# A change to a kernel

A Trainium2 kernel in Tile for eight cores. Each change is traced through the code before it is run; then its result is given, and at the end why.

## The inputs

From the reference program:

~~~python
kernel_name = 'mk_seq_preln_d1_jaxref_r4_a5176c'
~~~

The reference program's inputs, by name, type and shape, before any split over the cores:

~~~text
L0_attn_x: bfloat16 [8, 512, 256]
L0_attn_qw: bfloat16 [256, 256]
L0_attn_qb: bfloat16 [256]
L0_attn_kw: bfloat16 [256, 256]
L0_attn_vw: bfloat16 [256, 256]
L0_attn_vb: bfloat16 [256]
L0_attn_ow: bfloat16 [256, 256]
L0_attn_ob: bfloat16 [256]
L0_attn_lna_w: bfloat16 [256]
L0_attn_lnb_w: bfloat16 [256]
L0_attn_lnc_w: bfloat16 [16]
L0_attn_lnd_w: bfloat16 [16]
L0_attn_lqw: bfloat16 [16, 16]
L0_attn_lqb: bfloat16 [16]
L0_attn_lkw: bfloat16 [16, 16]
L0_attn_lkb: bfloat16 [16]
L0_attn_lvw: bfloat16 [16, 16]
L0_attn_lvb: bfloat16 [16]
L0_ffn_router_weight: bfloat16 [32, 256]
L0_ffn_router_bias: bfloat16 [32]
L0_ffn_gate_w: bfloat16 [32, 128, 256]
L0_ffn_up_w: bfloat16 [32, 128, 256]
L0_ffn_down_w: bfloat16 [32, 256, 128]
L0_ffn_shared_gate_w: bfloat16 [256, 256]
L0_ffn_shared_up_w: bfloat16 [256, 256]
L0_ffn_shared_down_w: bfloat16 [256, 256]
~~~

## The kernel

This version passes the check below.

~~~python
from concourse import mybir
import concourse.bass as bass
BF = mybir.dt.bfloat16
F32 = mybir.dt.float32
ALU = mybir.AluOpType
ACTF = mybir.ActivationFunctionType
AX = mybir.AxisListType
EPS = 1e-5
def input_shard_spec():
    c8 = ("core_a", "core_b", "hbm")
    return {n: (c8, None, None) for n in ("L0_attn_x", "L0_ffn_gate_w", "L0_ffn_up_w", "L0_ffn_down_w")}
def kernel(tc, ins, outs):
    nc = tc.nc
    V, S, G, T, SP = nc.vector, nc.scalar, nc.gpsimd, nc.tensor, nc.sync
    I = {k.replace("L0_", ""): v for k, v in ins.items()}
    out = outs[0]
    x = I["attn_x"][0]
    groups = [list(range(8))]
    from contextlib import ExitStack
    with ExitStack() as es:
        cp = es.enter_context(tc.tile_pool(name="const", bufs=1))
        wk = es.enter_context(tc.tile_pool(name="work", bufs=1))
        fp = es.enter_context(tc.tile_pool(name="ffn", bufs=5))
        ps = es.enter_context(tc.tile_pool(name="psum", bufs=3, space=bass.MemoryType.PSUM))
        ps3 = es.enter_context(tc.tile_pool(name="psum3", bufs=2, space=bass.MemoryType.PSUM))
        ps1 = es.enter_context(tc.tile_pool(name="psum1", bufs=1, space=bass.MemoryType.PSUM))
        cnt = [0]
        def ct(shape, dt=F32, pool=cp):
            cnt[0] += 1
            return pool.tile(shape, dt, name=f"t{cnt[0]}", tag=f"t{cnt[0]}")
        def psg():
            return ps3.tile([128, 512], F32, name="psg", tag="g")
        def psw():
            return ps1.tile([128, 512], F32, name="psw", tag="w")
        turn = [0]
        def psgb():
            turn[0] += 1
            if turn[0] % 3 == 0:
                return ps1.tile([128, 1024], BF, name="pswb", tag="w")
            return ps3.tile([128, 1024], BF, name="psgb", tag="g")
        def psm():
            return ps.tile([128, 512], F32, name="psm", tag="m")
        def psmb():
            return ps.tile([128, 1024], BF, name="psmb", tag="m")
        I32 = mybir.dt.int32
        ET = mybir.EngineType
        obr = ct([128, 256], BF)
        SP.dma_start(out=obr[:], in_=I["attn_ob"][:].partition_broadcast(128))
        xs = ct([128, 4, 256], BF)
        SP.dma_start(out=xs[:], in_=x.rearrange("(j p) h -> p j h", p=128))
        gn, un, dn = ct([128, 4, 256], BF), ct([128, 4, 256], BF), ct([128, 4, 256], BF)
        SP.dma_start(out=gn[:], in_=I["ffn_gate_w"].rearrange("e i h -> i e h"))
        SP.dma_start(out=un[:], in_=I["ffn_up_w"].rearrange("e i h -> i e h"))
        SP.dma_start(out=dn[:].rearrange("p e (a i) -> p e a i", a=2), in_=I["ffn_down_w"].rearrange("e (p a) i -> p e a i", a=2))
        xa = ct([16, 256], BF)
        S.dma_start(out=xa[:], in_=x[0:16, :])
        rwn = ct([32, 256], BF)
        S.dma_start(out=rwn[:], in_=I["ffn_router_weight"][:, :])
        rbr = ct([128, 32], BF)
        S.dma_start(out=rbr[:], in_=I["ffn_router_bias"][:].partition_broadcast(128))
        nat = {}
        def lnat(n, eng):
            t = ct([128, 2, 256], BF)
            eng.dma_start(out=t[:], in_=I[n].rearrange("(k p) c -> p k c", p=128))
            nat[n] = t
        for n in ("attn_qw", "attn_kw", "attn_vw", "attn_ow", "ffn_shared_gate_w", "ffn_shared_up_w", "ffn_shared_down_w"):
            lnat(n, SP)
        ident = ct([128, 128], BF)
        G.memset(ident[:], 0.0)
        G.affine_select(out=ident[:], in_=ident[:], compare_op=ALU.not_equal, fill=1.0, base=0,
                        pattern=[[-1, 128]], channel_multiplier=1)
        l3 = ct([16, 53], BF)
        for i, n in enumerate(("lqw", "lkw", "lvw")):
            G.dma_start(out=l3[:, i * 16:(i + 1) * 16], in_=I["attn_" + n][:, :])
        for i, n in enumerate(("lqb", "lkb", "lvb", "lnc_w", "lnd_w")):
            G.dma_start(out=l3[:, 48 + i:49 + i], in_=I["attn_" + n][:].unsqueeze(1))
        vr = ct([4, 256], BF)
        for i, n in enumerate(("attn_lna_w", "attn_lnb_w", "attn_qb", "attn_vb")):
            G.dma_start(out=vr[i:i + 1, :], in_=I[n][:].unsqueeze(0))
        mask4 = ct([64, 4], BF)
        G.memset(mask4[:], 1.0)
        G.affine_select(out=mask4[:], in_=mask4[:], compare_op=ALU.is_ge, fill=0.0, base=0,
                        pattern=[[-16, 4]], channel_multiplier=1)
        G.affine_select(out=mask4[:], in_=mask4[:], compare_op=ALU.is_ge, fill=0.0, base=15,
                        pattern=[[16, 4]], channel_multiplier=-1)
        bones = ct([64, 4], BF)
        V.tensor_scalar(bones[:], mask4[:], 1.0 / 16, None, op0=ALU.mult)
        ones = ct([128, 128], BF)
        V.memset(ones[:], 1.0)
        mhalf = ct([128, 4], F32)
        V.memset(mhalf[:], -0.5)
        cmat = ct([64, 4, 16], BF)
        V.scalar_tensor_tensor(
            cmat[:], mask4[:].unsqueeze(2).to_broadcast([64, 4, 16]), -1.0 / 16,
            ident[0:64, 0:64].rearrange("p (h d) -> p h d", h=4), op0=ALU.mult, op1=ALU.add)
        rep = ct([16, 4, 16], BF)
        V.tensor_copy(rep[:], ident[0:16, 0:16].unsqueeze(1).to_broadcast([16, 4, 16]))
        dsel = ct([64, 16], F32)
        V.tensor_reduce(dsel[:], ident[0:64, 0:64].rearrange("p (h d) -> p d h", h=4), axis=AX.X, op=ALU.max)
        id2 = ct([16, 2, 16], BF)
        V.tensor_copy(id2[:], ident[0:16, 0:16].unsqueeze(1).to_broadcast([16, 2, 16]))
        ones16 = ct([16, 128], F32)
        V.memset(ones16[:], 1.0)
        tri = ct([128, 4, 4], F32)
        V.memset(tri[:], 0.0)
        for g_ in range(1, 4):
            V.memset(tri[:, g_, 0:g_], 1.0)
        qT = ct([64, 4, 32], F32)
        V.memset(qT[:], 0.0)
        qTb = ct([64, 4, 32], BF)
        V.memset(qTb[:], 0.0)
        kTb = ct([64, 4, 32], BF)
        V.memset(kTb[:], 0.0)
        msk4 = mask4[:].unsqueeze(2).to_broadcast([64, 4, 16])
        cm = cmat[:].rearrange("p h d -> p (h d)")
        id64 = ident[0:64, 0:64]
        def rsq(dst, src):
            n = src.shape[-1]
            G.tensor_tensor(dst, src, mhalf[0:src.shape[0], 0:n], op=ALU.pow)
        iof = ct([32, 32], F32)
        G.iota(iof[:], pattern=[[1, 32]], base=0, channel_multiplier=0, allow_small_or_imprecise_dtypes=True)
        ones_f = ct([32, 1], F32)
        V.memset(ones_f[:], 1.0)
        same = ct([32, 8, 2, 2], BF)
        G.affine_select(out=same[:].rearrange("p c g b -> p (c g b)"), in_=ones[0:32, 0:32], compare_op=ALU.is_gt, fill=0.0, base=0,
                        pattern=[[1, 32]], channel_multiplier=-1)
        gsel = ct([32, 2], BF)
        idr = ident[0:32, 0:32].rearrange("p (c g b) -> p g c b", c=8, g=2)
        with nc.allow_low_precision(reason="0/1 sums"):
            for g_ in range(2):
                V.tensor_reduce(gsel[:, g_:g_ + 1], idr[:, g_], axis=AX.XY, op=ALU.max)
        g16 = ct([32, 1], F32)
        V.tensor_scalar(g16[:], gsel[:, 1:2], 16.0, None, op0=ALU.mult)
        for g_ in range(2):
            V.tensor_scalar(same[:, :, g_, :], same[:, :, g_, :], gsel[:, g_:g_ + 1], None, op0=ALU.mult)
        cidx = ct([32, 1], BF)
        ioe = ct([32, 16], F32)
        G.iota(ioe[:], pattern=[[1, 16]], base=0, channel_multiplier=0, allow_small_or_imprecise_dtypes=True)
        ide = ct([32, 8, 2], F32)
        V.tensor_tensor(ide[:], idr[:, 0], idr[:, 1], op=ALU.add)
        V.tensor_tensor(ide[:].rearrange("p c b -> p (c b)"), ide[:].rearrange("p c b -> p (c b)"), ioe[:], op=ALU.mult)
        with nc.allow_low_precision(reason="integers below 16"):
            V.tensor_reduce(cidx[:], ide[:].rearrange("p c b -> p (c b)"), axis=AX.X, op=ALU.add)
        wall = [ct([128, 8, 1536], BF) for _ in range(2)]
        dall = ct([16, 8], F32)
        every = [ct([128, 8, 512], BF) for _ in range(2)]
        cc = es.enter_context(tc.collective(replica_groups=groups, shared_outs=[w_[:] for w_ in wall] + [dall[:]] + [e_[:] for e_ in every], sems=5))
        def gather(i, dst, src, pat="R p f -> S p R f"):
            inc = cc.remote_dma_broadcast_einops(dst[:], src[:], remote_sem=cc.sems[i], repeat=pat)
            cc.wait_inc(cc.sems[i], inc, acquire=[dst[:]])
        def own_stream():
            for q in range(2):
                mine = ct([128, 2, 768], BF)
                for b in range(2):
                    p_ = psgb()
                    for m, src in enumerate((gn, un, dn)):
                        for k in range(2):
                            T.transpose(p_[:, m * 256 + k * 128:m * 256 + (k + 1) * 128], src[:, 2 * q + b, k * 128:(k + 1) * 128], ident[:])
                    S.copy(mine[:, b, 0:512], p_[:, 0:512])
                    (S.copy if (q, b) != (0, 1) else V.tensor_copy)(mine[:, b, 512:768].rearrange("p (q a) -> p a q", a=2), p_[:, 512:768].rearrange("p (a q) -> p a q", a=2))
                    yield 0.75
                gather(q, wall[q], mine[:].rearrange("p b f -> p (b f)"))
        def route(lg, P, J, res):
            t_ = lambda shape, dt=F32: ct(shape, dt)
            th = t_([P, J, 32])
            S.activation(th[:], lg, ACTF.Tanh, scale=0.5)
            yield 0.45
            sf = t_([P, J, 4, 8])
            V.scalar_tensor_tensor(sf[:].rearrange("p j g e -> p j (g e)"), th[:], 0.5, rb5[0:P].unsqueeze(1).to_broadcast([P, J, 32]),
                                   op0=ALU.mult, op1=ALU.add)
            s = t_([P, J, 32])
            G.tensor_scalar(s[:], th[:], 0.5, 0.5, op0=ALU.mult, op1=ALU.add)
            yield 0.3
            m8 = t_([P, J, 4, 8])
            for j in range(J):
                for g_ in range(4):
                    V.max(m8[:, j, g_, :], sf[:, j, g_, :])
            yield 0.1 + 0.31 * J
            gs = t_([P, J, 4])
            V.tensor_tensor(gs[:], m8[:, :, :, 0], m8[:, :, :, 1], op=ALU.add)
            yield 0.25
            sh = [P, J, 4, 4]
            a_g = gs[:].unsqueeze(3).to_broadcast(sh)
            b_g = gs[:].unsqueeze(2).to_broadcast(sh)
            gt, eq = t_(sh), t_(sh)
            V.tensor_tensor(eq[:], b_g, a_g, op=ALU.is_equal)
            V.tensor_tensor(gt[:], b_g, a_g, op=ALU.is_gt)
            V.tensor_tensor(eq[:], eq[:], tri[0:P].unsqueeze(1).to_broadcast(sh), op=ALU.mult)
            yield 0.6
            V.tensor_tensor(gt[:], gt[:], eq[:], op=ALU.add)
            yield 0.25
            rk_ = t_([P, J, 4])
            V.tensor_reduce(rk_[:], gt[:], axis=AX.X, op=ALU.add)
            yield 0.25
            tm = t_([P, J, 36])
            V.memset(tm[:, :, 32:36], -1e30)
            V.scalar_tensor_tensor(tm[:, :, 0:32].rearrange("p j (g e) -> p j g e", g=4), rk_[:].unsqueeze(3).to_broadcast([P, J, 4, 8]), 1.5, sf[:],
                                   op0=ALU.is_lt, op1=ALU.mult)
            yield 0.25
            v8 = t_([P, J, 8])
            for j in range(J):
                V.max(v8[:, j, :], tm[:, j, 0:32])
            yield 0.15 + 0.1 * J
            V.memset(v8[:, :, 4:8], -1e30)
            yield 0.15
            tr = t_([P, J, 36])
            for j in range(J):
                V.match_replace(tr[:, j, :], v8[:, j, :], tm[:, j, :], 1e30)
            yield 0.15 + 0.1 * J
            ws = t_([P, J])
            if J == 1:
                V.scalar_tensor_tensor(s[:], tr[:, :, 0:32], 1e29, s[:], op0=ALU.is_ge, op1=ALU.mult, accum_out=ws[:])
            else:
                V.scalar_tensor_tensor(s[:], tr[:, :, 0:32], 1e29, s[:], op0=ALU.is_ge, op1=ALU.mult)
                yield 0.3
                V.tensor_reduce(ws[:], s[:], axis=AX.X, op=ALU.add)
            yield 0.3
            V.tensor_scalar(ws[:], ws[:], 1e-20, None, op0=ALU.add)
            yield 0.2
            V.reciprocal(ws[:], ws[:])
            yield 0.2
            w = t_([P, J, 32], BF)
            V.scalar_tensor_tensor(w[:], s[:], 2.5, ws[:].unsqueeze(2).to_broadcast([P, J, 32]), op0=ALU.mult, op1=ALU.mult)
            res["w"] = w
            yield 0.25
        rwT = ct([128, 2, 32], BF)
        xT = ct([128, 2, 512], BF)
        xn = ct([128, 4, 256], BF)
        xnT = [ct([128, 2, 256], BF) for _ in range(2)]
        obc = ct([128, 2], BF)
        cols = ct([128, 2, 4], BF)
        cols4 = ct([64, 4, 4], BF)
        lna, lnb = cols[:, :, 0], cols[:, :, 1]
        qb4, vb4 = cols4[:, :, 2], cols4[:, :, 3]
        act, actf, OH = ct([32, 1], BF), ct([32, 1], F32), ct([32, 32], BF)
        row = ct([1, 40], I32)
        rowN = ct([1, 64], I32)
        wTa = ct([32, 16], BF)
        wdr = nc.dram_tensor("wdr_slots", [32, 512], BF, kind="Internal")
        wb = [ct([128, 8, 256], BF) for _ in range(4)]
        wsl = ct([32, 512], BF)
        acc = [ps1.tile([128, 2, 256], F32, name=f"acc{b}", tag=f"acc{b}") for b in range(2)]
        obr2 = ct([1, 2, 256], BF)
        rb5 = ct([128, 32], F32)
        nat_t = {n: ct([128, 2, 256], BF) for n in nat}
        owT = ct([64, 4, 256], BF)
        def tr_nat(n, q):
            p_ = psgb()
            for ko in range(2):
                for k in range(2):
                    T.transpose(p_[:, k * 256 + ko * 128:k * 256 + (ko + 1) * 128], nat[n][:, ko, k * 128:(k + 1) * 128], ident[:])
            q(nat_t[n][:].rearrange("p k o -> p (k o)"), p_[:, 0:512])
        def main_stream():
            for b in (1, 0):
                av = acc[b][:].rearrange("p j h -> p (j h)")
                T.matmul(av, lhsT=ident[:], rhs=xs[:, 2 * b:2 * b + 2, :].rearrange("p j h -> p (j h)"), start=True, stop=False, skip_group_check=True)
                T.matmul(av, lhsT=ones[0:1, :], rhs=obr[0:1, :].unsqueeze(1).to_broadcast([1, 2, 256]), start=False, stop=False, skip_group_check=True)
            for k in range(2):
                xp = psgb()
                for j in range(4):
                    T.transpose(xp[:, j * 128:(j + 1) * 128], xs[:, j, k * 128:(k + 1) * 128], ident[:])
                S.copy(xT[:, k, :], xp[:, 0:512])
            rwp = psmb()
            for k in range(2):
                T.transpose(rwp[:, k * 32:(k + 1) * 32], rwn[:, k * 128:(k + 1) * 128], ident[0:32, 0:32])
            for k in range(2):
                T.transpose(rwp[:, 128 + k * 128:256 + k * 128], obr[:, k * 128:(k + 1) * 128], ident[:])
            mv4 = ct([128, 4, 2])
            sts = [ct([128, 6]) for _ in range(4)]
            for j in (2, 3, 0, 1):
                V.bn_stats(sts[j][:], acc[j // 2][:, j % 2, :])
            for j in (2, 3, 0, 1):
                V.bn_aggr(mv4[:, j, :], sts[j][:])
            yield 1.2
            V.tensor_copy(rwT[:].rearrange("p k e -> p (k e)"), rwp[:, 0:64])
            V.tensor_copy(obc[:], rwp[:, 128:384].rearrange("p (k o) -> p k o", k=2)[:, :, 0])
            v4 = ct([128, 4])
            V.tensor_scalar(v4[:], mv4[:, :, 1], EPS, None, op0=ALU.add)
            r4 = ct([128, 4])
            rsq(r4[:], v4[:])
            V.tensor_scalar(rb5[:], rbr[:], 0.5, None, op0=ALU.add)
            yield 0.6
            lgp = psm()
            for j in range(4):
                for k in range(2):
                    T.matmul(lgp[:, j * 32:(j + 1) * 32], lhsT=xT[:, k, j * 128:(j + 1) * 128], rhs=rwT[:, k, :], start=(k == 0), stop=False)
                for k in range(2):
                    T.matmul(lgp[:, j * 32:(j + 1) * 32], lhsT=obc[:, k:k + 1].to_broadcast([128, 128]), rhs=rwT[:, k, :], start=False, stop=(k == 1))
            for k in range(2):
                T.matmul(lgp[:, 128:160], lhsT=ones[:], rhs=rwT[:, k, :], start=(k == 0), stop=(k == 1))
            yield 0.8
            lg = ct([128, 4, 32])
            b432 = [128, 4, 32]
            V.tensor_tensor(lg[:], mv4[:, :, 0:1].to_broadcast(b432), lgp[:, 128:160].unsqueeze(1).to_broadcast(b432), op=ALU.mult)
            yield 0.3
            V.tensor_tensor(lg[:], lgp[:, 0:128].rearrange("p (j e) -> p j e", j=4), lg[:], op=ALU.subtract)
            yield 0.3
            V.tensor_tensor(lg[:], lg[:], r4[:].unsqueeze(2).to_broadcast(b432), op=ALU.mult)
            yield 0.3
            res = {}
            nmr = ct([128, 4])
            V.scalar_tensor_tensor(nmr[:], mv4[:, :, 0], -1.0, r4[:], op0=ALU.mult, op1=ALU.mult)
            def norm_stream():
                for b in (1, 0):
                    for j in (2 * b, 2 * b + 1):
                        S.activation(xn[:, j, :], acc[b][:, j % 2, :], ACTF.Identity, scale=r4[:, j:j + 1], bias=nmr[:, j:j + 1])
                    yield 1.2
                    xp = psgb()
                    for k in range(2):
                        for j in range(2):
                            T.transpose(xp[:, k * 256 + j * 128:k * 256 + (j + 1) * 128], xn[:, 2 * b + j, k * 128:(k + 1) * 128], ident[:])
                    yield 0.5
                    S.copy(xnT[b][:].rearrange("p k t -> p (k t)"), xp[:, 0:512])
                    yield 0.5
            spawn(0.8, norm_stream())
            yield from route(lg[:], 128, 4, res)
            w4 = res["w"]
            p_ = psmb()
            for j in range(4):
                T.transpose(p_[0:32, j * 128:(j + 1) * 128], w4[:, j, :], ident[:])
            wTm = ct([32, 512], BF)
            S.copy(wTm[:], p_[0:32, 0:512])
            yield 0.5
            actm = ct([32, 1], F32)
            V.tensor_reduce(actm[:], p_[0:32, 16:512], axis=AX.X, op=ALU.max)
            yield 0.7
            V.tensor_scalar(act[:], actm[:], 0.0, None, op0=ALU.is_gt)
            V.tensor_scalar(actf[:], actm[:], 0.0, None, op0=ALU.is_gt)
            yield 0.3
            lp_ = psm()
            T.matmul(lp_[0:32, 0:1], lhsT=same[:].rearrange("p c g b -> p (c g b)"), rhs=act[:], start=True, stop=True)
            yield 0.2
            rkc = ct([32, 1], F32)
            V.tensor_tensor(rkc[:], lp_[0:32, 0:1], g16[:], op=ALU.add)
            yield 0.2
            V.tensor_scalar(OH[:], iof[:], rkc[:, 0:1], actf[:, 0:1], op0=ALU.is_equal, op1=ALU.mult)
            yield 0.35
            wsp = psm()
            T.matmul(wsp[0:32, :], lhsT=OH[:], rhs=wTm[:], start=True, stop=True)
            lq_ = psm()
            T.matmul(lq_[0:1, 0:32], lhsT=cidx[:], rhs=OH[:], start=True, stop=True)
            T.matmul(lq_[0:1, 32:34], lhsT=act[:], rhs=gsel[:], start=True, stop=True)
            yield 0.4
            S.copy(wsl[:], wsp[0:32, :])
            V.tensor_scalar(row[:, 0:32], lq_[0:1, 0:32], 768.0, None, op0=ALU.mult)
            V.tensor_copy(row[:, 32:34], lq_[0:1, 32:34])
            SP.dma_start(out=wdr[:, :], in_=wsl[:])
            for c in (0, 2, 1, 3):
                SP.dma_start(out=wb[c][:], in_=wdr[c * 8:(c + 1) * 8, 0:256].partition_broadcast(128))
            yield 0.5
        def diff_stream(o_it):
            df = ct([64, 4, 16], F32)
            V.tensor_tensor(df[:], o_it[1][:], o_it[0][:], op=ALU.subtract)
            yield 0.27
            da = ct([64, 1], F32)
            V.tensor_reduce(da[:], df[:].rearrange("p j t -> p (j t)"), axis=AX.X, op=ALU.add, apply_absolute_value=True)
            yield 0.3
            dp = psm()
            T.matmul(dp[0:16, 0:1], lhsT=dsel[:], rhs=da[:], start=True, stop=True)
            yield 0.4
            dm = ct([16, 1], F32)
            V.tensor_copy(dm[:], dp[0:16, 0:1])
            yield 0.2
            gather(2, dall, dm, "R p f -> S p (R f)")
        brk = ct([128, 1], F32)
        def break_stream():
            dtp = psm()
            T.matmul(dtp[:, 0:8], lhsT=ones16[:], rhs=dall[:], start=True, stop=True)
            yield 0.4
            tot = ct([128, 1], F32)
            V.tensor_reduce(tot[:], dtp[:, 0:8], axis=AX.X, op=ALU.add)
            yield 0.2
            V.tensor_scalar(tot[:], tot[:], 1.0 / (8 * 16 * 512 * 16), None, op0=ALU.mult)
            yield 0.2
            rhsv = ct([128, 1], F32)
            V.tensor_scalar(rhsv[:], tot[:], 0.1, 0.01, op0=ALU.mult, op1=ALU.add)
            yield 0.2
            V.tensor_tensor(brk[:], tot[:], rhsv[:], op=ALU.is_lt)
            yield 0.2
        def attn_stream():
            colp = psmb()
            for k in range(2):
                T.transpose(colp[:, k * 4:k * 4 + 4], vr[:, k * 128:(k + 1) * 128], ident[0:4, 0:4])
            for j in range(4):
                T.transpose(colp[0:64, 8 + j * 4:12 + j * 4], vr[:, j * 64:(j + 1) * 64], ident[0:4, 0:4])
            yield 0.3
            V.tensor_copy(cols[:].rearrange("p k c -> p (k c)"), colp[:, 0:8])
            V.tensor_copy(cols4[:].rearrange("p k c -> p (k c)"), colp[0:64, 8:24])
            rp = psm()
            T.matmul(rp[0:64, 0:53], lhsT=rep[:].rearrange("p h d -> p (h d)"), rhs=l3[:], start=True, stop=True)
            st = ct([16, 6])
            V.bn_stats(st[:], xa[:])
            yield 0.5
            mv = ct([16, 2])
            V.bn_aggr(mv[:], st[:])
            lrep = ct([64, 53], F32)
            V.tensor_copy(lrep[:], rp[0:64, 0:53])
            yield 0.25
            va = ct([16, 1])
            V.tensor_scalar(va[:], mv[:, 1:2], 1.0 + EPS, EPS * EPS, op0=ALU.mult, op1=ALU.add)
            ra = ct([16, 1])
            rsq(ra[:], va[:])
            lcols = ct([64, 5], BF)
            V.tensor_copy(lcols[:], lrep[:, 48:53])
            bdn = []
            for i in range(3):
                t = ct([64, 4, 16], BF)
                V.tensor_tensor(t[:], lrep[:, i * 16:(i + 1) * 16].unsqueeze(1).to_broadcast([64, 4, 16]), msk4, op=ALU.mult)
                bdn.append(t)
            lcd = ct([64, 1], F32)
            V.scalar_tensor_tensor(lcd[:], lrep[:, 51:52], 0.25, lrep[:, 52:53], op0=ALU.mult, op1=ALU.mult)
            yield 1.2
            y2 = ct([16, 256], BF)
            V.tensor_scalar(y2[:], xa[:], mv[:, 0:1], ra[:, 0:1], op0=ALU.subtract, op1=ALU.mult)
            lcdm = ct([64, 64], BF)
            V.tensor_scalar(lcdm[:], id64, lcd[:, 0:1], None, op0=ALU.mult)
            bp = psm()
            bflat = [t[:].rearrange("p h d -> p (h d)") for t in bdn]
            T.matmul(bp[0:64, 0:64], lhsT=bflat[0], rhs=cm, start=True, stop=True)
            T.matmul(bp[0:64, 64:128], lhsT=bflat[1], rhs=cm, start=True, stop=True)
            T.matmul(bp[0:64, 128:192], lhsT=bflat[2], rhs=id64, start=True, stop=True)
            T.matmul(bp[0:64, 192:193], lhsT=cm, rhs=lcols[:, 0:1], start=True, stop=True)
            yield 0.3
            bd = ct([64, 192], BF)
            V.tensor_copy(bd[:], bp[0:64, 0:192])
            lqbc = ct([64, 1], F32)
            V.tensor_copy(lqbc[:], bp[0:64, 192:193])
            BDq, BDk, BDv = bd[:, 0:64], bd[:, 64:128], bd[:, 128:192]
            yp = psmb()
            for k in range(2):
                T.transpose(yp[:, k * 16:(k + 1) * 16], y2[:, k * 128:(k + 1) * 128], ident[0:16, 0:16])
            lwp = psm()
            T.matmul(lwp[:, 0:64], lhsT=ones[0:64, :], rhs=lcdm[:], start=True, stop=True)
            yield 0.3
            ypv = yp[:, 0:32].rearrange("p (k t) -> p k t", k=2)
            qaT = ct([128, 2, 16], BF)
            V.tensor_tensor(qaT[:], ypv, lna.unsqueeze(2).to_broadcast([128, 2, 16]), op=ALU.mult)
            kbT = ct([128, 2, 16], BF)
            V.tensor_tensor(kbT[:], ypv, lnb.unsqueeze(2).to_broadcast([128, 2, 16]), op=ALU.mult)
            lwr = ct([128, 64], F32)
            V.tensor_copy(lwr[:], lwp[:, 0:64])
            yield 0.4
            qkv = psm()
            for i, (n, src) in enumerate((("kw", kbT), ("qw", qaT), ("vw", kbT))):
                for j in range(4):
                    for k in range(2):
                        T.matmul(qkv[0:64, i * 64 + j * 16:i * 64 + (j + 1) * 16], lhsT=nat_t["attn_" + n][:, k, j * 64:(j + 1) * 64],
                                 rhs=src[:, k, :], start=(k == 0), stop=(k == 1))
            yield 1.4
            pv = lambda i: qkv[0:64, i * 64:(i + 1) * 64].rearrange("p (j t) -> p j t", j=4)
            V.tensor_copy(kTb[:, :, 0:16], pv(0))
            V.tensor_tensor(qTb[:, :, 0:16], pv(1), qb4.unsqueeze(2).to_broadcast([64, 4, 16]), op=ALU.add)
            V.tensor_tensor(qT[:, :, 0:16], pv(1), qb4.unsqueeze(2).to_broadcast([64, 4, 16]), op=ALU.add)
            vrep = ct([64, 4, 4, 16], BF)
            V.tensor_tensor(vrep[:], pv(2).unsqueeze(2).to_broadcast([64, 4, 4, 16]),
                            vb4.unsqueeze(2).unsqueeze(3).to_broadcast([64, 4, 4, 16]), op=ALU.add)
            tkp = psm()
            T.matmul(tkp[:, 0:64], lhsT=lcols[:, 1:2].to_broadcast([64, 128]), rhs=cm, start=True, stop=False, skip_group_check=True)
            for j in range(4):
                T.matmul(tkp[32 * j:32 * (j + 1), 0:64], lhsT=kTb[:, j, :], rhs=BDk, start=False, stop=True, skip_group_check=True)
            sqk = ct([128, 64])
            S.activation(sqk[:], tkp[:, 0:64], ACTF.Square)
            yield 1.0
            vk = ct([128, 4])
            V.tensor_reduce(vk[:], sqk[:].rearrange("p (h d) -> p h d", h=4), axis=AX.X, op=ALU.add)
            yield 0.25
            V.tensor_scalar(vk[:], vk[:], 1.0 / 16, EPS, op0=ALU.mult, op1=ALU.add)
            rk = ct([128, 4])
            rsq(rk[:], vk[:])
            vip = psg()
            T.matmul(vip[0:64, 0:256], lhsT=lcols[:, 2:3].to_broadcast([64, 64]),
                     rhs=id64.unsqueeze(1).to_broadcast([64, 4, 64]), start=True, stop=False, skip_group_check=True)
            for j in range(4):
                T.matmul(vip[0:64, j * 64:(j + 1) * 64], lhsT=vrep[:, j].rearrange("p r t -> p (r t)"), rhs=BDv, start=False, stop=True,
                         skip_group_check=True)
            mskb = mask4[:].unsqueeze(1).unsqueeze(3).to_broadcast([64, 4, 4, 16])
            BDvi = ct([64, 4, 4, 16], BF)
            V.tensor_tensor(BDvi[:], vip[0:64, 0:256].rearrange("p (j h d) -> p j h d", j=4, h=4), mskb, op=ALU.mult)
            yield 1.5
            kn1 = ct([128, 4, 16])
            V.tensor_tensor(kn1[:], tkp[:, 0:64].rearrange("p (h d) -> p h d", h=4), rk[:].unsqueeze(2).to_broadcast([128, 4, 16]), op=ALU.mult)
            yield 0.25
            kn = ct([128, 64], BF)
            V.tensor_tensor(kn[:], kn1[:].rearrange("p h d -> p (h d)"), lwr[:], op=ALU.mult)
            yield 0.25
            knp = psmb()
            T.transpose(knp[0:64, 0:128], kn[:], ident[:])
            yield 0.2
            BDkn = ct([64, 4, 4, 16], BF)
            V.tensor_tensor(BDkn[:], knp[0:64, 0:128].rearrange("p (j t) -> p j t", j=4)[:, :, 0:16].unsqueeze(2).to_broadcast([64, 4, 4, 16]),
                            mskb, op=ALU.mult)
            o_it = []
            of2 = ct([64, 4, 2, 16], BF)
            for it in range(3):
                tp = psm()
                T.matmul(tp[0:64, 0:128], lhsT=BDq, rhs=qTb[:].rearrange("p j t -> p (j t)"), start=True, stop=True)
                yield 0.2
                sq = wk.tile([64, 128], BF, name="sq", tag="sq")
                S.activation(sq[:], tp[0:64, 0:128], ACTF.Square, bias=lqbc[:, 0:1])
                tb = wk.tile([64, 128], BF, name="tb", tag="tb")
                V.tensor_scalar(tb[:], tp[0:64, 0:128], lqbc[:, 0:1], None, op0=ALU.add)
                yield 0.4
                lp = psm()
                for j in range(4):
                    T.matmul(lp[32 * j:32 * (j + 1), 64:68], lhsT=sq[:, 32 * j:32 * (j + 1)], rhs=bones[:], start=True, stop=True)
                for j in range(4):
                    T.matmul(lp[32 * j:32 * (j + 1), 0:64], lhsT=tb[:, 32 * j:32 * (j + 1)],
                             rhs=BDkn[:, j].rearrange("p h k -> p (h k)"), start=True, stop=True)
                yield 0.6
                vq = wk.tile([128, 4], F32, name="vq", tag="vq")
                V.tensor_scalar(vq[:], lp[:, 64:68], EPS, None, op0=ALU.add)
                rq = wk.tile([128, 4], F32, name="rq", tag="rq")
                rsq(rq[:], vq[:])
                lv = lp[:, 0:64].rearrange("p (h k) -> p h k", h=4)
                mx = wk.tile([128, 4], F32, name="mx", tag="mx")
                V.tensor_reduce(mx[:], lv, axis=AX.X, op=ALU.max)
                yield 0.25
                dd = wk.tile([128, 4, 16], F32, name="dd", tag="dd")
                V.tensor_tensor(dd[:], lv, mx[:].unsqueeze(2).to_broadcast([128, 4, 16]), op=ALU.subtract)
                yield 0.75
                V.tensor_tensor(dd[:], dd[:], rq[:].unsqueeze(2).to_broadcast([128, 4, 16]), op=ALU.mult)
                th = wk.tile([128, 64], F32, name="th", tag="th")
                S.activation(th[:], dd[:].rearrange("p h k -> p (h k)"), ACTF.Tanh, scale=0.5)
                yield 0.75
                bb = wk.tile([128, 64], F32, name="bb", tag="bb")
                V.tensor_scalar(bb[:], th[:], -1.0, 1.0, op0=ALU.mult, op1=ALU.add)
                yield 0.25
                V.reciprocal(bb[:], bb[:])
                yield 0.6
                ee = wk.tile([128, 4, 16], F32, name="ee", tag="ee")
                V.scalar_tensor_tensor(ee[:].rearrange("p h k -> p (h k)"), th[:], 1.0, bb[:], op0=ALU.add, op1=ALU.mult)
                yield 0.27
                sm = wk.tile([128, 4], F32, name="sm", tag="sm")
                V.tensor_reduce(sm[:], ee[:], axis=AX.X, op=ALU.add)
                yield 0.25
                V.reciprocal(sm[:], sm[:])
                yield 0.22
                at = wk.tile([128, 4, 16], BF, name="at", tag="at")
                V.tensor_tensor(at[:], ee[:], sm[:].unsqueeze(2).to_broadcast([128, 4, 16]), op=ALU.mult)
                yield 0.25
                ap_ = psmb()
                T.transpose(ap_[0:64, 0:128], at[:].rearrange("p h k -> p (h k)"), ident[:])
                yield 0.2
                aT = wk.tile([64, 128], BF, name="aT", tag="aT")
                V.tensor_copy(aT[:], ap_[0:64, 0:128])
                yield 0.25
                op_ = psm()
                for j in range(4):
                    T.matmul(op_[0:64, 32 * j:32 * (j + 1)], lhsT=BDvi[:, j].rearrange("p h d -> p (h d)"),
                             rhs=aT[:, 32 * j:32 * (j + 1)], start=True, stop=True)
                yield 0.3
                ov = op_[0:64, 0:128].rearrange("p (j t) -> p j t", j=4)
                if it < 2:
                    V.tensor_tensor(qTb[:], qT[:], ov, op=ALU.add)
                if it > 0:
                    V.tensor_copy(of2[:, :, it - 1, :], ov[:, :, 0:16])
                if it == 0:
                    V.tensor_tensor(qT[:], qT[:], ov, op=ALU.add)
                if it < 2:
                    o = ct([64, 4, 16], F32)
                    V.tensor_copy(o[:], ov[:, :, 0:16])
                    o_it.append(o)
                yield 0.3
                if it == 1:
                    spawn(0.0, diff_stream(o_it))
            x1p = psm()
            for j in range(4):
                T.matmul(x1p[0:32, 0:256], lhsT=of2[:, j].rearrange("p v t -> p (v t)"), rhs=owT[:, j, :], start=(j == 0), stop=False)
            T.matmul(x1p[0:32, 0:256], lhsT=ones[0:1, 0:32], rhs=obr[0:1, :], start=False, stop=False)
            T.matmul(x1p[0:32, 0:256], lhsT=id2[:].rearrange("p v t -> p (v t)"), rhs=xa[:], start=False, stop=True)
            yield 0.8
            sta = ct([32, 6])
            V.bn_stats(sta[:], x1p[0:32, 0:256])
            yield 0.45
            mva = ct([32, 2])
            V.bn_aggr(mva[:], sta[:])
            yield 0.2
            vva = ct([32, 1])
            V.tensor_scalar(vva[:], mva[:, 1:2], EPS, None, op0=ALU.add)
            rra = ct([32, 1])
            rsq(rra[:], vva[:])
            yield 0.9
            xna = ct([32, 256])
            V.tensor_scalar(xna[:], x1p[0:32, 0:256], mva[:, 0:1], rra[:, 0:1], op0=ALU.subtract, op1=ALU.mult)
            yield 0.5
            hl = ct([32, 2, 256], BF)
            V.tensor_copy(hl[:, 0, :], xna[:])
            yield 0.25
            V.tensor_tensor(hl[:, 1, :], xna[:], hl[:, 0, :], op=ALU.subtract)
            yield 0.45
            hp = psmb()
            for i in range(2):
                for k in range(2):
                    T.transpose(hp[:, (i * 2 + k) * 32:(i * 2 + k + 1) * 32], hl[:, i, k * 128:(k + 1) * 128], ident[0:32, 0:32])
            yield 0.4
            hT = ct([128, 2, 2, 32], BF)
            V.tensor_copy(hT[:].rearrange("p i k t -> p (i k t)"), hp[:, 0:128])
            yield 0.3
            lap = psm()
            for i in range(2):
                for k in range(2):
                    T.matmul(lap[0:32, 0:32], lhsT=hT[:, i, k, :], rhs=rwT[:, k, :], start=(i + k == 0), stop=(i + k == 2))
            yield 0.3
            res = {}
            yield from route(lap[0:32, 0:32].unsqueeze(1), 32, 1, res)
            wap = psmb()
            T.transpose(wap[0:32, 0:32], res["w"][:, 0, :], ident[0:32, 0:32])
            yield 0.3
            yield from break_stream()
            h0, h1 = hT[:, 0, :, 0:16], hT[:, 0, :, 16:32]
            hd = ct([128, 2, 16], F32)
            V.tensor_tensor(hd[:], h0, h1, op=ALU.subtract)
            od = ct([64, 4, 16], F32)
            V.tensor_tensor(od[:], of2[:, :, 0], of2[:, :, 1], op=ALU.subtract)
            wlo = ct([32, 16], F32)
            V.tensor_copy(wlo[:], wap[0:32, 16:32])
            wd = ct([32, 16], F32)
            V.tensor_tensor(wd[:], wap[0:32, 0:16], wlo[:], op=ALU.subtract)
            yield 0.6
            V.scalar_tensor_tensor(wTa[:], wd[:], brk[0:32, 0:1], wlo[:], op0=ALU.mult, op1=ALU.add)
            V.scalar_tensor_tensor(xnT[0][:, :, 0:16], hd[:], brk[:, 0:1], h1, op0=ALU.mult, op1=ALU.add)
            of = ct([64, 4, 16], BF)
            V.scalar_tensor_tensor(of[:], od[:], brk[0:64, 0:1], of2[:, :, 1], op0=ALU.mult, op1=ALU.add)
            wsa = psm()
            T.matmul(wsa[0:32, 0:16], lhsT=OH[:], rhs=wTa[:], start=True, stop=True)
            yield 0.4
            wTs = ct([32, 32, 16], BF)
            V.tensor_tensor(wTs[:], wsa[0:32, 0:16].unsqueeze(1).to_broadcast([32, 32, 16]),
                            ident[0:32, 0:32].unsqueeze(2).to_broadcast([32, 32, 16]), op=ALU.mult)
            for j in range(4):
                T.matmul(acc[0][0:16, 0, :], lhsT=of[:, j, :], rhs=owT[:, j, :], start=False, stop=False, skip_group_check=True)
            yield 0.6
            wbp = psm()
            T.matmul(wbp[:], lhsT=ones[0:32, :], rhs=wTs[:].rearrange("p e t -> p (e t)"), start=True, stop=True)
            yield 0.4
            for c in range(4):
                V.tensor_copy(wb[c][:, :, 0:16], wbp[:, c * 128:(c + 1) * 128].rearrange("p (e t) -> p e t", e=8))
            flX = ct([32, 1], F32)
            V.tensor_reduce(flX[:], wTa[:], axis=AX.X, op=ALU.max)
            yield 0.9
            flN = ct([32, 1], BF)
            V.tensor_scalar(flN[:], flX[:], 0.0, actf[:, 0:1], op0=ALU.is_gt, op1=ALU.is_gt)
            yield 0.2
            anyp = psm()
            T.matmul(anyp[0:1, 0:1], lhsT=flN[:], rhs=ones[0:32, 0:1], start=True, stop=True)
            T.matmul(anyp[0:1, 32:64], lhsT=flN[:], rhs=ident[0:32, 0:32], start=True, stop=True)
            yield 0.2
            V.tensor_copy(rowN[:, 0:1], anyp[0:1, 0:1])
            V.tensor_copy(rowN[:, 32:64], anyp[0:1, 32:64])
        def qkv_stream():
            for n in ("kw", "qw", "vw"):
                tr_nat("attn_" + n, S.copy)
                yield 0.55
        def prep_stream():
            for n in ("gate", "up", "down"):
                tr_nat(f"ffn_shared_{n}_w", S.copy)
                yield 0.8
            owp = psgb()
            for j in range(4):
                for k in range(2):
                    T.transpose(owp[0:64, j * 256 + k * 128:j * 256 + (k + 1) * 128], nat["attn_ow"][:, k, j * 64:(j + 1) * 64], ident[:])
            S.copy(owT[:].rearrange("p j o -> p (j o)"), owp[0:64, :])
            yield 1.0
        sgT, suT, sdT = (nat_t[f"ffn_shared_{n}_w"] for n in ("gate", "up", "down"))
        wf = [w_[:].rearrange("p c f -> p (c f)") for w_ in wall]
        why = "a sum of one-hot selected indices below 16, times 768"
        def regs(r0, n, engines=(ET.PE,), hi=15 * 768):
            _, vals = nc.values_load_multi_w_load_instructions(row[0:1, r0:r0 + n], engines=engines, min_val=0, max_val=hi,
                                                               skip_runtime_bounds_check_because=why)
            return list(vals)
        U = 8
        ENG = (ET.PE, ET.Activation, ET.DVE)
        def gu(gl, ul, b, wbe, n=256, st=None):
            g = psg()
            for k in range(2):
                T.matmul(g[:, 0:n], lhsT=gl(k), rhs=xnT[b][:, k, 0:n], start=(k == 0), stop=(k == 1))
            for k in range(2):
                T.matmul(g[:, 256:256 + n], lhsT=ul(k), rhs=xnT[b][:, k, 0:n], start=(k == 0), stop=(k == 1))
            sg_ = st[0] if st else fp.tile([128, 256], BF, name="sg", tag="sg")
            S.activation(sg_[:, 0:n], g[:, 0:n], ACTF.Silu)
            h1 = st[1] if st else fp.tile([128, 256], BF, name="h1", tag="h1")
            V.tensor_tensor(h1[:, 0:n], sg_[:, 0:n], g[:, 256:256 + n], op=ALU.mult)
            if wbe is None:
                return h1
            if callable(wbe):
                wbe = wbe()
            h2 = st[2] if st else fp.tile([128, 256], BF, name="h2", tag="h2")
            V.tensor_tensor(h2[:, 0:n], h1[:, 0:n], wbe, op=ALU.mult)
            return h2
        def down(h, dl, b):
            for j in range(2):
                T.matmul(acc[b][:, j, :], lhsT=h[:, j * 128:(j + 1) * 128], rhs=dl, start=False, stop=False, skip_group_check=True)
        def wbc(s):
            w_ = psw()
            T.matmul(w_[:, 0:256], lhsT=ident[0:32, s:s + 1].to_broadcast([32, 128]), rhs=wsl[:, 256:512], start=True, stop=True)
            o_ = fp.tile([128, 256], BF, name="wbs", tag="wbs")
            S.copy(o_[:], w_[:, 0:256])
            return o_[:]
        LAG = 2
        pend = []
        def flush(n):
            while len(pend) > n:
                down(*pend.pop(0))
        def shared(b):
            sh = lambda t, m: (lambda k: t[:, k, m * 128:(m + 1) * 128])
            for m in range(2):
                pend.append((gu(sh(sgT, m), sh(suT, m), b, None), sdT[:, m, :], b))
                yield 0.5
                flush(LAG)
                yield 0.25
        def slot(q, s, r, b, st=None):
            at_ = lambda o, n: wf[q][:, bass.ds(r + o, n)]
            h = gu(lambda k: at_(k * 128, 128), lambda k: at_(256 + k * 128, 128), b, wb[2 * q + s // 8][:, s % 8, :] if b == 0 else (lambda: wbc(16 * q + s)), st=st)
            return h, at_(512, 256), b
        def group(q, b):
            for s in range(U):
                if s % 4 == 0:
                    rr = regs(16 * q + s, 4)
                pend.append(slot(q, s, rr[s % 4], b))
                yield 0.66 if b else 0.52
                flush(LAG)
                yield 0.27
        def rest(q, b, s=U):
            (n_,) = nq[q]
            with tc.If(n_ > s):
                rr = regs(16 * q + s, 2)
                for d in [slot(q, s + i, rr[i], b, fix[i]) for i in range(2)]:
                    down(*d)
                if s + 2 < 16:
                    rest(q, b, s + 2)
        def finish_half(b):
            ob_ = ct([128, 512], BF)
            S.copy(ob_[:], acc[b][:].rearrange("p j h -> p (j h)"))
            gather(3 + b, every[b], ob_)
            ov = out.rearrange("r (j p) h -> p r j h", p=128)
            for j in range(2):
                SP.dma_start(out=ov[:, :, 2 * b + j, :], in_=every[b][:, :, j * 256:(j + 1) * 256])
        fix = [[ct([128, 256], BF) for _ in range(3)] for _ in range(2)]
        nq = []
        def ffn_b():
            yield from shared(1)
            yield max(0.0, 18.0 - clock[0])
            nq.extend(regs(32 + q, 1, ENG, 16) for q in range(2))
            for q in range(2):
                yield from group(q, 1)
                rest(q, 1)
                yield 1.6
            flush(0)
            yield 0.5
            finish_half(1)
        def ffn_a():
            (fany,) = nc.values_load_multi_w_load_instructions(rowN[0:1, 0:1], engines=ENG, min_val=0, max_val=32, skip_runtime_bounds_check_because=why)[1]
            with tc.If(fany != 0):
                for e in range(32):
                    (fe,) = nc.values_load_multi_w_load_instructions(rowN[0:1, 32 + e:33 + e], engines=ENG, min_val=0, max_val=1, skip_runtime_bounds_check_because=why)[1]
                    with tc.If(fe != 0):
                        q, o = (e % 4) // 2, (2 * (e // 4) + e % 2) * 768
                        wbx = psm()
                        T.matmul(wbx[:, 0:16], lhsT=ident[0:32, e:e + 1].to_broadcast([32, 128]), rhs=wTa[:], start=True, stop=True)
                        h = gu(lambda k: wf[q][:, o + k * 128:o + (k + 1) * 128], lambda k: wf[q][:, o + 256 + k * 128:o + 256 + (k + 1) * 128], 0, wbx[:, 0:16], 16, fix[0])
                        T.matmul(acc[0][0:16, 0, :], lhsT=h[:, 0:16], rhs=wf[q][:, o + 512:o + 768], start=False, stop=False, skip_group_check=True)
            rest(0, 0)
            rest(1, 0)
            yield from group(0, 0)
            yield from group(1, 0)
            yield from shared(0)
            flush(0)
            finish_half(0)
        clock = [0.0]
        live = []
        def spawn(dt_, g_):
            live.append([clock[0] + dt_, len(live) + 50, g_])
        def merge(*streams):
            live.extend([t, i, g_] for i, (t, g_) in enumerate(streams))
            while live:
                live.sort(key=lambda v: (v[0], v[1]))
                clock[0] = live[0][0]
                cur = live[0]
                dt_ = next(cur[2], None)
                if dt_ is None:
                    live.remove(cur)
                else:
                    cur[0] += dt_
        if True:
            merge((3.0, main_stream()), (4.8, own_stream()), (7.0, qkv_stream()), (6.8, attn_stream()), (9.0, prep_stream()), (12.5, ffn_b()))
            for _ in ffn_a():
                pass
~~~

## The check

Each version is built for the chip and then run in the instruction-level simulator with its race detector on. The run must end, and the outputs must be finite and agree with the reference within bounds. A version can fail by a data race, a semaphore race, a deadlock, NaN or inf, wrong values, a read of memory that it has not written, or a refusal by the build. The simulator fills memory that was never written with NaN and refuses most reads of bytes that still belong to an earlier tile. Tile gives a tile its slot at its first write; tiles of one tag take their slots in the order in which the code first writes them, while other ready work may be reordered; a deadlock over slots is found when the kernel is built. The race detector takes semaphore waits and drains, with what follows from them, as order. Queue order serves between TensorE's matmuls and transposes, except in the row-tile case below; on another engine it does not order a compute instruction's write after an earlier compute instruction's read, whatever the distance. It also counts as data races, when nothing orders them, two engines on one PSUM bank and 32-partition quadrant, reads included; two matmuls from different row tiles of one tiling mode into one bank and quadrant; and two Pool instructions in which different Q7 cores both read or both write the same 16 partitions, the cores being counted from each operand's start partition. A wait on an engine's compute instruction covers its earlier compute instructions. Most reads of SBUF or PSUM bytes last written under another tensor's name are refused, padding included.

## Change 1, to the kernel above

~~~diff
--- before.py
+++ after.py
@@ -782,6 +782,7 @@
                 else:
                     cur[0] += dt_
         if True:
-            merge((3.0, main_stream()), (4.8, own_stream()), (7.0, qkv_stream()), (6.8, attn_stream()), (9.0, prep_stream()), (12.5, ffn_b()))
+            for g_ in ((3.0, own_stream()), (3.0, main_stream()), (7.0, qkv_stream()), (9.0, prep_stream()), (6.8, attn_stream()), (12.5, ffn_b())):
+                merge(g_)
             for _ in ffn_a():
                 pass
~~~

### Trace

1. One hunk. The single `merge(...)` of six streams becomes a loop that runs `merge(g_)` per stream: own, main, qkv, prep, attn, ffn_b. No instruction, shape, tile or semaphore index is added or removed. Altered: the emission order, hence the order of first writes on PSUM tags "m" (3 slots), "g" (2) and "w" (1), the `psgb` turn counter, and the `clock` values.

2. Does the Python still run? `g_` is a tuple such as `(3.0, own_stream())`, so `merge(*streams)` receives one stream and `for i, (t, g_) in enumerate(streams)` unpacks it. `while live` drains `live`, spawned streams included. `clock[0]` is overwritten on each trip, so 3.0 after own's end is legal. In ffn_b, shared(1) takes 2 × 0.75 from 12.5, giving 14.0, and `yield max(0.0, 18.0 - clock[0])` yields 4.0. Only the generator's end gives None.

3. Does a stream now read a name before its writer is emitted?
 - own: `gn, un, dn, ident`, all written before the streams.
 - main: `xs, obr, rwn, rbr, same, gsel, cidx, iof`, all from the preamble; its own `rwT, obc, rb5` precede `lgp`, `lg` and `route`.
 - qkv and prep: `nat` and `ident` only.
 - attn: `nat_t["attn_*"]` from qkv, `owT` from prep, `rwT, OH, actf, rb5` from main. All three precede attn.
 - ffn_b: `wall` from own, `xnT[1]`, `wsl`, `row`, `acc[1]` from main, `sgT/suT/sdT` from prep.
No read comes first. Had attn come before prep, the `owT` read in `x1p` would have failed, but the list puts prep earlier.

4. Do overwrites keep their order? `S.copy(xnT[b]...)` is in norm_stream, spawned within main and drained by main's merge. Attn later writes `xnT[0][:, :, 0:16]`. The `wb[c]` DMA is in main, attn's `wb[c][:, :, 0:16]` copy follows. `acc[0]` is started in main, read by bn_stats and norm, then attn adds `of` with `start=False`, then ffn_a adds. The start matmuls precede every addition, so no `first_mm` clears later sums.

5. Does the break path hold? `spawn(0.0, diff_stream(o_it))` fires at it==1 in attn's merge. Diff lasts about 1.2 units to `gather(2, dall, ...)`; iteration 2 alone exceeds 5 units, and `break_stream` comes after that, x1p and route. So `dall` is written before `dtp` reads it.

6. Can slots deadlock? A cycle needs a later tile of a tag to be required before an earlier one's last read.
 - own: four `psgb` tiles, turns 1 to 4, tags g, g, w, g; each is copied out right after its transposes.
 - main and norm: turns 5 to 8, each followed by an S.copy. On "m": `rwp` is read out before `lgp`; `p_` is read by wTm and actm before `lp_`; `lp_` by rkc before `wsp`; `wsp` and `lq_` hold two.
 - qkv and prep: turns 9 to 15, the last one `owp` on w, each copied out.
 - attn: `bp, yp, lwp` follow one another, three at most; `qkv, tkp`, then `knp`; per iteration `tp, lp, ap_, op_` plus diff's `dp`. The `op_` reads are emitted before diff is spawned. `wap` outlives `dtp` but its reads of `wlo` and `wd` need only `wap`.
 - ffn_b: `g` and `psw` tiles are read within `gu`; pending `h2` tiles stay at the LAG depth, two or three of five.
No cycle appears, and fewer streams are open at once than before.

7. Bank conflicts or row tiles? PSUM still takes 3+2+1+2 = 8 banks. Every reused slot has readers whose release Tile waits on, and accesses in one bank by two engines are given semaphores by Tile. Matmul operands all start at partition 0, so only column tiles vary.

8. Collectives: sems 0 and 1 now go out first, then 2, 4, 3, one each and in the same order on all cores. Each core emits its broadcast before its own `wait_inc`, so no core waits for a send that sits behind a wait on a peer. The internals of `gather`'s library calls are not printed.

9. Control flow: `rest(q, 1)` opens `tc.If` in ffn_b, now after all of attn. `row` is written in main before `regs(32 + q, ...)`, and `rowN` in attn before ffn_a. Registers are loaded just before use, as in the unchanged functions. SBUF totals are equal, since each `ct` is still called once.

10. Forecast: the reorder is a valid topological order and costs only overlap. The riskiest access is attn's read of `owT` and `OH`, closed by the placement of prep and main ahead of attn in the list. A pass is expected.

Verdict before the run: it passes the check (chance of passing: 90 in 100).

### Result

The version passed the check.

## Why change 1 passed

A near version read memory that it had not written, or went out of bounds:

~~~text
concourse.bass_interp.WorkerFailure: Worker process crashed during simulation: 2 (exit code 1), 5 (exit code 1), 6 (exit code 1), 7 (exit code 1), 8 (exit code 1)
Worker 2 raised RuntimeError: Attempt to read data for sbuf tensor t73_250 (id: 76) accessed memory that's uninitialized
(The other workers' errors are in this exception's `raised`, and on stderr.)
~~~

From that version to this one:

~~~diff
--- before.py
+++ after.py
@@ -783,5 +783,5 @@
                     cur[0] += dt_
         if True:
-            for g_ in ((3.0, own_stream()), (3.0, main_stream()), (7.0, qkv_stream()), (6.8, attn_stream()), (9.0, prep_stream()), (12.5, ffn_b())):
+            for g_ in ((3.0, own_stream()), (3.0, main_stream()), (7.0, qkv_stream()), (9.0, prep_stream()), (6.8, attn_stream()), (12.5, ffn_b())):
                 merge(g_)
             for _ in ffn_a():
~~~

The new order could most easily have broken at `owT`. Prep fills it with `S.copy(owT[:].rearrange("p j o -> p (j o)"), owp[0:64, :])`. Attn reads it in the `x1p` matmuls, `rhs=owT[:, j, :]`, and again in the matmuls into `acc[0]`. With one `merge` per stream, no shared clock interleaves the two any more; list position alone decides which is emitted first. Tile orders a read behind a write only if the write was traced earlier.

The line that keeps it right is the list itself, with `(9.0, prep_stream())` before `(6.8, attn_stream())`. The near version swaps exactly those two. Its message names `t73_250`. Counting the `ct` calls from `obr` as t1, the seven `nat_t` tiles are t66 to t72 and `owT` is t73. The message thus names the tile but not the instruction; the read is likely the first `x1p` matmul. The simulator's rule, that a plain matmul may not read never-written memory, decides it.

In the former single merge the yield times protected this: prep began at 9.0 and needed 2.4 units before the copy, while attn from 6.8 spends 17.52 units in its three iterations before `x1p`. The other names attn needs come from main and qkv, both earlier in the list.

On a chip. No chip run of this version is shown, and a pass in the simulator leaves that open.

The trace in hindsight. The forecast was right. Step 3 decided it: it put prep's `owT` ahead of attn's `x1p` and said the opposite order would fail, which the near version's message confirms. Two clauses are false, without harm. Step 8 says that no core waits for a send that sits behind a wait on a peer, but the sends on sems 4 and 3 carry `acc`, which sums products of the gathered `wall`; the sends on 0, 1 and 2 carry no gathered data, so there is still no cycle. Step 9 says that registers are loaded just before use, but those in `nq` are loaded ahead of the groups in ffn_b and used again by `rest` in ffn_a. Recounted: diff takes 1.17 units and iteration 2 takes 5.84; `psgb` turns run 4 for own, 4 for main and norm, 7 for qkv and prep; PSUM is 3+2+1+2 = 8 banks. Step 6 leaves out attn's `vip` on tag "g", which is read by the `BDvi` multiply before any later "g" tile. Step 8 left the collective's internals open; `cc.wait_inc` executes nothing by default and holds later accesses to the acquired buffers. The pass settles that doubt for the simulator.

To carry over. When interleaved instruction streams are emitted one after another, list for each stream the values it reads that another stream writes, and check that each such value's writer comes earlier in the new order.
